# A change to a kernel

A Trainium2 kernel in raw Bass. Each change is traced through the code before it is run; then its result is given, and at the end why.

## The inputs

The reference program's inputs, by name, type and shape:

~~~text
x: float32 [16, 112, 256]
ctx_1024: float32 [16, 375, 256]
L0_xattn_Wq: float32 [256, 256]
L0_xattn_bq: float32 [256]
L0_xattn_Wk: float32 [256, 256]
L0_xattn_bk: float32 [256]
L0_xattn_Wv: float32 [256, 256]
L0_xattn_bv: float32 [256]
L0_ffn_w_router: float32 [256, 8]
L0_ffn_w_gating: float32 [256, 8]
L0_ffn_w_gate: float32 [8, 256, 1024]
L0_ffn_w_up: float32 [8, 256, 1024]
L0_ffn_w_down: float32 [8, 1024, 256]
~~~

## The kernel

This version passes the check below. Parts that the changes do not touch are left out, as marked.

~~~python
import concourse.bass as bass
from concourse import mybir
from contextlib import ExitStack
def xattn_ffn_kernel(nc, x, ctx, wq, bq, wk, bk, wv, bv, w_router, w_gating, w_gate, w_up, w_down, out):
    fp32, fp32r = mybir.dt.float32, mybir.dt.float32r
    ALU, ACT, AX = mybir.AluOpType, mybir.ActivationFunctionType, mybir.AxisListType
    B, TQ, D = x.shape
    TK = ctx.shape[1]
    E, _, F = w_gate.shape
    P = 128
    DK = D // P
    KT = 3
    KP = TK // KT
    SK = TK + TK % 2
    PAIRS = B // 2
    TP = 2 * TQ
    T = B * TQ
    CH = 4
    TC = T // CH
    BC = B // CH
    HALVES = 2
    FH = F // HALVES
    FT = FH // P
    STEPS = HALVES * CH * FT
    LAG = 2
    HS = 4
    SCALE = float(D) ** -0.5
    EPS = 1e-5
    TEMP = 0.1
    DMA = 16
# ... lines 31 to 36 left out
    cw_dram = nc.dram_tensor("cw_dram", (E, T), fp32).ap()
    es = ExitStack()
    with es:
        def sb(name, shape, dt=fp32):
            return es.enter_context(nc.sbuf_tensor(name, shape, dt))
        def sem(name):
            return es.enter_context(nc.semaphore(name))
        def at_least(engine, semaphore, count):
            if not isinstance(count, int) or count > 0:
                engine.wait_ge(semaphore, count)
# ... lines 47 to 73 left out
        ct_hi = sb("ct_hi", [P, 2, DK, SK], fp32r)
# ... lines 75 to 77 left out
        xt_lo = sb("xt_lo", [P, DK, TP], fp32r)
        q_hi = sb("q_hi", [P, DK, TP], fp32r)
        q_lo = sb("q_lo", [P, DK, TP], fp32r)
        pt_hi = sb("pt_hi", [KP, 2, KT, TQ], fp32r)
        pt_lo = sb("pt_lo", [KP, 2, KT, TQ], fp32r)
        st_hi = sb("st_hi", [P, DK, TP], fp32r)
        st_lo = sb("st_lo", [P, DK, TP], fp32r)
        bn1 = sb("bn1", [TQ, B, 6])
        mv1 = sb("mv1", [TQ, B, 2])
# ... lines 87 to 122 left out
        at0 = 4 * DK * D
        at_hi, at_lo = [hs_f[:, at0 + i * DK * TP:at0 + (i + 1) * DK * TP].rearrange("p (k n) -> p k n", k=DK)
                        for i in range(2)]
        wqk_raw = [sb(n, [P, DK, D]) for n in ("wq_raw", "wk_raw")]
        wv_raw = sb("wv_raw", [P, DK, D])
        act = sb("act", [P, 2, TC])
        hid = sb("hid", [P, 2, TC])
        ps = es.enter_context(nc.psum_tensor("ps", [P, 8, 512], fp32))
        ps_x = ps[:, 0, 0:DK * TP].rearrange("p (k t) -> p k t", k=DK)
        ps_qb = ps[0:TQ, 0, DK * TP:DK * TP + 4].rearrange("p (b n) -> p b n", b=2)
        ps_c = ps[:, 1:3, 0:TK]
        ps_s = [ps[0:TQ, 3 + b, 0:SK] for b in range(2)]
        ps_p = [ps[0:KP, 5 + b, 0:KT * TQ].rearrange("p (t q) -> p t q", t=KT) for b in range(2)]
        ps_a = ps[0:TQ, 5, :].rearrange("p (b n) -> p b n", b=2)
        ps_at = ps[:, 5, 0:DK * TP].rearrange("p (k t) -> p k t", k=DK)
        ps_o = ps[0:TQ, 6, :].rearrange("p (b n) -> p b n", b=2)
        ps_x2 = ps[:, 7, 0:DK * TP].rearrange("p (k t) -> p k t", k=DK)
        ps_l = ps[0:TQ, 7, DK * TP:DK * TP + 4 * E].rearrange("p (b n) -> p b n", b=2)
        ps_wt = [ps[:, 5 + i, :].rearrange("p (k n) -> p k n", k=DK) for i in range(2)]
        ps_m = ps[:, 3, :].rearrange("p (k n) -> p k n", k=DK)
        ps_b = ps[:, 4, 0:4 * DK].rearrange("p (a two) -> p a two", two=2)
        ps_c0 = ps[0:TQ, 4, 4 * DK:4 * DK + 1]
        ps_g = [ps[:, i, 0:TC] for i in range(2)]
        ps_u = [ps[:, 2 + i, 0:TC] for i in range(2)]
        ps_d = [ps[:, 4 + 2 * i:6 + 2 * i, 0:TC] for i in range(2)]
        ps_cw = ps[:, 6, 0:TQ]
        ps_y = [ps[0:TQ, 4 + 2 * i:6 + 2 * i, :] for i in range(2)]
        x_first, x_rest = sem("x_first"), sem("x_rest")
        weights_in, biases_in, router_in = sem("weights_in"), sem("biases_in"), sem("router_in")
        wv_in, bv_in = sem("wv_in"), sem("bv_in")
# ... lines 153 to 158 left out
        xt_ready, ct_ready, q_ready = sem("xt_ready"), sem("ct_ready"), sem("q_ready")
        scores_ready, pt_ready, mix_ready = sem("scores_ready"), sem("pt_ready"), sem("mix_ready")
        at_ready, o_ready, x2t_ready, logits_ready = sem("at_ready"), sem("o_ready"), sem("x2t_ready"), sem("logits_ready")
        xt_hi_done, ct_hi_done, q_hi_done, probs_done = sem("xt_hi_done"), sem("ct_hi_done"), sem("q_hi_done"), sem("probs_done")
        pt_hi_done, mix_done, at_hi_done, st_hi_done = sem("pt_hi_done"), sem("mix_done"), sem("at_hi_done"), sem("st_hi_done")
        xt_lo_done, ct_lo_done, q_lo_done, pt_lo_done = sem("xt_lo_done"), sem("ct_lo_done"), sem("q_lo_done"), sem("pt_lo_done")
        at_lo_done, st_lo_done = sem("at_lo_done"), sem("st_lo_done")
        stats1_done, xn_done = sem("stats1_done"), sem("xn_done")
        stats2_done, xn2_done = sem("stats2_done"), sem("xn2_done")
        top_done, top_all_done, neg_top_done, mass_inverted = sem("top_done"), sem("top_all_done"), sem("neg_top_done"), sem("mass_inverted")
        x1_done, logits_done = sem("x1_done"), sem("logits_done")
        norm_step, bias1_done, bias2_done = sem("norm_step"), sem("bias1_done"), sem("bias2_done")
        bv_added, cn_hi_done, cn_lo_done = sem("bv_added"), sem("cn_hi_done"), sem("cn_lo_done")
        ctx_in, nat_in, h_in_done = sem("ctx_in"), sem("nat_in"), sem("h_in_done")
        cw_step, lg_exp, cw_ready, cw_rows_ready, cw_rows_done, cw_stored = (
# ... lines 174 to 180 left out
        def inside(p):
            return not isinstance(p, int) or 0 <= p < PAIRS
        def three(w_high, w_low, m_high, m_low):
            return [(w_high, m_high), (w_high, m_low), (w_low, m_high)]
        def accumulate(dst, passes, first=True, last=True):
            for i, (w, m) in enumerate(passes):
                ins = nc.tensor.matmul(dst, w, m, start=first and i == 0, stop=last and i == len(passes) - 1)
            return ins
        def low(dst, src, high):
            return nc.vector.tensor_tensor(dst, src, high.bitcast(fp32), ALU.subtract)
        def half_weights(parts, half):
            gate = parts[:, half, 0, :].rearrange("p (k f) -> p k f", k=DK)
            up = parts[:, half, 1, :].rearrange("p (k f) -> p k f", k=DK)
            down = parts[:, half, 2, :].rearrange("p (t d) -> p t d", t=FT)
            return gate, up, down
# ... lines 196 to 198 left out
        def _(sp):
# ... lines 200 to 206 left out
            sp.dma_start(ctx_nat[:], ctx_v[0]).then_inc(nat_in, DMA)
            sp.dma_start(xs[:, 2:B, :], x_v[:, 2:B, :]).then_inc(x_rest, DMA)
            sp.dma_start(bv_all, bv[None, :].broadcast_to((TQ, D))).then_inc(bv_in, DMA)
            sp.dma_start(wv_raw[:], wv.rearrange("(k p) n -> p k n", p=P)).then_inc(wv_in, DMA)
            with nc.allow_non_contiguous_dma("a few short rows"):
                for i, src in enumerate((w_router, w_gating)):
                    sp.dma_start(wr_raw[:, :, i * E:(i + 1) * E], src.rearrange("(k p) n -> p k n", p=P)).then_inc(router_in, DMA)
            def load_ctx(p):
                sp.wait_ge(ct_ready, 2 * p)
                sp.dma_start(ctx_raw, ctx_v[p]).then_inc(ctx_in, DMA)
            def load_nat(p):
                sp.wait_ge(cn_lo_done, 2 * p)
                sp.dma_start(ctx_nat[:], ctx_v[p]).then_inc(nat_in, DMA)
            def keep_input(p):
                sp.wait_ge(st_hi_done, p + 1)
                sp.wait_ge(st_lo_done, p + 1)
                sp.dma_start(h_in_hi[:, :, bass.ds(p * TP, TP)].bitcast(fp32), st_hi[:, :, :].bitcast(fp32)).then_inc(h_in_done, DMA)
                sp.dma_start(h_in_lo[:, :, bass.ds(p * TP, TP)].bitcast(fp32), st_lo[:, :, :].bitcast(fp32)).then_inc(h_in_done, DMA)
            def load_weights(e, half):
                at_least(sp, w_done, 2 * e + half)
                for i, v in enumerate((gate_v, up_v)):
                    sp.dma_start(w_raw[:, i, :].rearrange("p (k f) -> p k f", k=DK), v[e, half]).then_inc(w_in, DMA)
                sp.dma_start(w_raw[:, 2, :].rearrange("p (t d) -> p t d", t=FT), down_v[e, half]).then_inc(w_in, DMA)
            def load_cw(e, c):
                sp.dma_start(cw_all[:, c * TC:(c + 1) * TC],
                             cw_dram[e, c * TC:(c + 1) * TC][None, :].broadcast_to((P, TC))).then_inc(cw_in[c], DMA)
            load_weights(0, 0)
            load_nat(1)
            load_ctx(1)
            load_ctx(2)
            load_nat(2)
            load_ctx(3)
            load_nat(3)
            with sp.Fori(2, PAIRS - 2) as p:
                load_ctx(p + 2)
                keep_input(p - 2)
                load_nat(p + 2)
            load_weights(0, 1)
            for p in range(PAIRS - 4, PAIRS):
                keep_input(p)
            sp.wait_ge(cw_rows_done, 1)
            sp.dma_start(cw_dram.rearrange("e (b t) -> (e b) t", t=TQ), cw_rows[:, :]).then_inc(cw_stored, DMA)
            sp.wait_ge(cw_stored, DMA)
            for c in range(CH):
                load_cw(0, c)
            with sp.Fori(0, E - 1) as e:
                load_weights(e + 1, 0)
                load_weights(e + 1, 1)
                for c in range(CH):
# ... lines 256 to 262 left out
        def _(pool):
# ... lines 264 to 275 left out
            def norm_terms(mv, var, root, shift, bias, n, steps, done):
                nc.gpsimd.tensor_tensor(var, mv[:, :, 1], eps_c[:, 0:n], ALU.add).then_inc(norm_step, 1)
                pool.wait_ge(norm_step, steps + 1)
                nc.gpsimd.tensor_tensor(root, var, power_c[:, 0:n], ALU.pow).then_inc(norm_step, 1)
                pool.wait_ge(norm_step, steps + 2)
                nc.gpsimd.tensor_tensor(shift, mv[:, :, 0], root, ALU.mult).then_inc(norm_step, 1)
                pool.wait_ge(norm_step, steps + 3)
                nc.gpsimd.tensor_tensor(bias, zero_c[:, 0:n], shift, ALU.subtract).then_inc(done, 1)
            def norm2_terms(p):
                pool.wait_ge(stats2_done, p + 1)
                norm_terms(mv2[:], var2[:], rstd2[:], shift2[:], bias2[:], 2, 3 * (p + 2), bias2_done)
            def low_ctx(p):
                for b in range(2):
                    pool.wait_ge(cn_hi_done, 2 * p + b + 1)
                    nc.gpsimd.tensor_tensor(cn_lo[:, bass.ds(p % 2, 1), b, :, :], ctx_nat[:, b, :].rearrange("p (s t d) -> p s t d", s=1, t=KT),
                                            cn_hi[:, bass.ds(p % 2, 1), b, :, :].bitcast(fp32), ALU.subtract).then_inc(cn_lo_done, 1)
            def add_bv(p):
                pool.wait_ge(xn_done, p + 1)
                for b in range(2):
                    rows = xs[:, bass.ds(2 * p + b, 1), :]
                    ins = nc.gpsimd.tensor_tensor(rows, rows, bv_all[:, None, :], ALU.add)
                ins.then_inc(bv_added, 1)
            def low_weights(e, half):
                n = 2 * e + half
                pool.wait_ge(w_hi_done, n + 1)
                for i, s in pieces:
                    ins = nc.gpsimd.tensor_tensor(w_lo[:, half, i, s], w_raw[:, i, s], w_hi[:, half, i, s].bitcast(fp32), ALU.subtract)
                ins.then_inc(w_done, 1)
            def pair(p):
                if inside(p - 2):
                    norm2_terms(p - 2)
                if inside(p + 1):
                    add_bv(p + 1)
                    low_ctx(p + 1)
            for i, rows in enumerate((slice(0, 2), slice(2, B))):
                pool.wait_ge(stats1_done, i + 1)
                norm_terms(mv1[:, rows], var1[:, rows], rstd1[:, rows], shift1[:, rows], bias1[:, rows],
                           rows.stop - rows.start, 3 * i, bias1_done)
                if i == 0:
                    low_ctx(0)
            pool.wait_ge(bv_in, DMA)
            add_bv(0)
            pair(0)
            low_weights(0, 0)
            pair(1)
            with pool.Fori(2, PAIRS - 2) as p:
                pair(p)
            for p in range(PAIRS - 2, PAIRS + 2):
                pair(p)
            def add_part(k, c):
                pool.wait_ge(part_done, k + 1)
                at_least(pool, acc_done, k - 2 * CH + 1)
                a = acc[:, :, c * TC:(c + 1) * TC]
                nc.gpsimd.tensor_tensor(a, a, part[:, c % 2, :, :], ALU.add).then_inc(acc_done, 1)
            def expert(e, first=False, last=False):
                if not first:
                    add_part(2 * CH * e - 1, CH - 1)
                low_weights(e, 1)
                if not first:
                    for c in range(CH):
                        add_part(2 * CH * e + c, c)
                if not last:
                    low_weights(e + 1, 0)
                for c in range(CH - 1):
                    add_part(2 * CH * e + CH + c, c)
# ... lines 341 to 345 left out
        def _(sc):
            def norm1(p):
                for b in range(2):
                    i = bass.ds(2 * p + b, 1)
                    ins = nc.scalar.activation(xn[:, b, :], xs[:, i, :], ACT.Identity, bias=bias1[:, i], scale=rstd1[:, i])
                ins.then_inc(xn_done, 1)
            def norm2(p):
                sc.wait_ge(bias2_done, p + 1)
                for b in range(2):
                    ins = nc.scalar.activation(xn2[:, b, :], xs[:, bass.ds(2 * p + b, 1), :], ACT.Identity,
                                               bias=bias2[:, b:b + 1], scale=rstd2[:, b:b + 1])
                ins.then_inc(xn2_done, 1)
            def xt_high(p):
                sc.wait_ge(xt_ready, p + 1)
                nc.scalar.copy(xt_hi[:], ps_x).then_inc(xt_hi_done, 1)
            def ct_high(p, b):
                sc.wait_ge(ct_ready, 2 * p + b + 1)
                nc.scalar.copy(ct_hi[:, b, :, 0:TK], ps_c).then_inc(ct_hi_done, 1)
            def q_high(p):
                sc.wait_ge(q_ready, p + 1)
                for j in range(DK):
                    ins = nc.scalar.activation(q_hi[:, j, :], ps_x[:, j, :], ACT.Identity, bias=qbias[:, j:j + 1])
                ins.then_inc(q_hi_done, 1)
            def exponentials(p):
                sc.wait_ge(neg_top_done, p + 1)
                for b in range(2):
                    nc.scalar.activation(probs[:, b, :], ps_s[b][:, 0:TK], ACT.Exp, bias=neg_top[:, b:b + 1],
                                         accum_out=mass[:, b:b + 1]).then_inc(probs_done, 1)
            def pt_high(p, b):
                sc.wait_ge(pt_ready, 2 * p + b + 1)
                nc.scalar.copy(pt_hi[:, b, :, :], ps_p[b]).then_inc(pt_hi_done, 1)
            def normalise(p):
                sc.wait_ge(mix_ready, p + 1)
                sc.wait_ge(mass_inverted, p + 1)
                for b in range(2):
                    ins = nc.scalar.activation(mix[:, b, :], ps_a[:, b, :], ACT.Identity, scale=inv_mass[:, b:b + 1])
                ins.then_inc(mix_done, 1)
            def at_high(p):
                sc.wait_ge(at_ready, p + 1)
                nc.scalar.copy(at_hi, ps_at).then_inc(at_hi_done, 1)
            def st_high(p):
                sc.wait_ge(x2t_ready, p + 1)
                at_least(sc, h_in_done, 2 * DMA * p)
                nc.scalar.copy(st_hi[:], ps_x2).then_inc(st_hi_done, 1)
            def cn_high(p):
                sc.wait_ge(nat_in, DMA * (p + 1))
                at_least(sc, mix_ready, p - 1)
                for b in range(2):
                    nc.scalar.copy(cn_hi[:, bass.ds(p % 2, 1), b, :, :],
                                   ctx_nat[:, b, :].rearrange("p (s t d) -> p s t d", s=1, t=KT)).then_inc(cn_hi_done, 1)
            def high_weights(e, half):
                n = 2 * e + half
                sc.wait_ge(w_in, 3 * DMA * (n + 1))
                at_least(sc, down_ready, CH * (n - 1))
                for i, s in pieces:
                    ins = nc.scalar.copy(w_hi[:, half, i, s], w_raw[:, i, s])
                ins.then_inc(w_hi_done, 1)
            for i, hi in enumerate((wqt_hi, wkt_hi)):
                sc.wait_ge(wt_ready, i + 1)
                nc.scalar.copy(hi, ps_wt[i]).then_inc(wt_hi_done, 1)
            sc.wait_ge(bias1_done, 1)
            norm1(0)
            ct_high(0, 0)
            xt_high(0)
            cn_high(0)
            sc.wait_ge(m_ready, 1)
            nc.scalar.mul(m_hi[:], ps_m, SCALE).then_inc(m_hi_done, 1)
            ct_high(0, 1)
            high_weights(0, 0)
            sc.wait_ge(vb_done, 1)
            q_high(0)
            sc.wait_ge(wv_in, DMA)
            nc.scalar.copy(wv_hi[:], wv_raw[:]).then_inc(wv_hi_done, 1)
            sc.wait_ge(router_in, 2 * DMA)
            nc.scalar.copy(wr_hi[:], wr_raw[:]).then_inc(wv_hi_done, 1)
            sc.wait_ge(bias1_done, 2)
            norm1(1)
            def pair(p):
                if inside(p - 1):
                    pt_high(p - 1, 0)
                    pt_high(p - 1, 1)
                if inside(p):
                    exponentials(p)
                if inside(p + 1):
                    xt_high(p + 1)
                    ct_high(p + 1, 0)
                if inside(p - 1):
                    normalise(p - 1)
                if inside(p - 2):
                    norm2(p - 2)
                if inside(p + 1):
                    ct_high(p + 1, 1)
                if inside(p - 1):
                    at_high(p - 1)
                if inside(p + 1):
                    cn_high(p + 1)
                    q_high(p + 1)
                if inside(p - 2):
                    st_high(p - 2)
                if inside(p + 2):
                    norm1(p + 2)
            pair(0)
            pair(1)
            with sc.Fori(2, PAIRS - 2) as p:
                pair(p)
            for p in range(PAIRS - 2, PAIRS + 2):
                pair(p)
            def expert(e, first=False, last=False):
                for s in range(STEPS):
                    n = STEPS * e + s
                    if first and s == LAG:
                        sc.wait_ge(cw_step, 2)
                        lgv = lg[:, :, :].rearrange("p (b two) e -> p b two e", two=2)
                        nc.scalar.activation(lgv[:, :, 0, :], lgv[:, :, 0, :], ACT.Exp)
                        nc.scalar.activation(lgv[:, :, 1, :], lgv[:, :, 1, :], ACT.Exp, scale=1.0 / TEMP).then_inc(lg_exp, 1)
                    if s == (2 * LAG if first else LAG):
                        high_weights(e, 1)
                    if s == STEPS // 2 + LAG and not last:
                        high_weights(e + 1, 0)
                    sc.wait_ge(gate_ready, n + 1)
                    at_least(sc, hid_done, n - 1)
                    nc.scalar.activation(act[:, s % 2, :], ps_g[s % 2], ACT.Silu).then_inc(act_done, 1)
                    sc.wait_ge(hid_done, n + 1)
# ... lines 469 to 474 left out
        def _(ve):
            def stats1(first, end):
                for b in range(first, end):
                    nc.vector.bn_stats(bn1[:, b, :], xs[:, b, :])
                nc.vector.drain()
                for b in range(first, end):
                    ins = nc.vector.bn_aggr(mv1[:, b, :], bn1[:, b, :])
                if end in (2, B):
                    ins.then_inc(stats1_done, 1)
            def xt_low(p):
                ve.wait_ge(xt_hi_done, p + 1)
                low(xt_lo[:], ps_x, xt_hi[:]).then_inc(xt_lo_done, 1)
            def ct_low(p, b):
                ve.wait_ge(ct_hi_done, 2 * p + b + 1)
                low(ct_lo[:, b, :, 0:TK], ps_c, ct_hi[:, b, :, 0:TK]).then_inc(ct_lo_done, 1)
            def q_low(p):
                ve.wait_ge(q_hi_done, p + 1)
                nc.vector.tensor_reduce(q_bk[:], ps_qb, AX.X, ALU.add)
                for j in range(DK):
                    ins = nc.vector.scalar_tensor_tensor(q_lo[:, j, :], ps_x[:, j, :], qbias[:, j:j + 1],
                                                         q_hi[:, j, :].bitcast(fp32), ALU.add, ALU.subtract)
                ins.then_inc(q_lo_done, 1)
            def maxima(p):
                for b in range(2):
                    ve.wait_ge(scores_ready, 2 * p + b + 1)
                    ins = nc.vector.tensor_reduce(top[:, b:b + 1], ps_s[b][:, 0:TK], AX.X, ALU.max)
                ins.then_inc(top_done, 1)
                ve.wait_ge(q_lo_done, p + 1)
                ve.wait_ge(top_done, p + 1)
                nc.vector.scalar_tensor_tensor(top_all[:], q_bk[:], c0[:, 0:1], top[:], ALU.add, ALU.add).then_inc(top_all_done, 1)
                ve.wait_ge(top_all_done, p + 1)
                nc.vector.scalar_tensor_tensor(neg_top[:], q_bk[:], c0[:, 0:1], top_all[:], ALU.add, ALU.subtract).then_inc(neg_top_done, 1)
            def pt_low(p, b):
                ve.wait_ge(pt_hi_done, 2 * p + b + 1)
                low(pt_lo[:, b, :, :], ps_p[b], pt_hi[:, b, :, :]).then_inc(pt_lo_done, 1)
            def invert_mass(p):
                ve.wait_ge(probs_done, 2 * p + 2)
                nc.vector.reciprocal(inv_mass[:], mass[:]).then_inc(mass_inverted, 1)
            def at_low(p):
                ve.wait_ge(at_hi_done, p + 1)
                low(at_lo, ps_at, at_hi).then_inc(at_lo_done, 1)
            def st_low(p):
                ve.wait_ge(st_hi_done, p + 1)
                low(st_lo[:], ps_x2, st_hi[:]).then_inc(st_lo_done, 1)
            def residual1(p):
                ve.wait_ge(o_ready, p + 1)
                ve.wait_ge(bv_added, p + 1)
                rows = xs[:, bass.ds(2 * p, 2), :]
                nc.vector.tensor_tensor(rows, rows, ps_o, ALU.add).then_inc(x1_done, 1)
            def stats2(p):
                ve.wait_ge(x1_done, p + 1)
                ve.wait_ge(o_ready, p + 1)
                for b in range(2):
                    ins = nc.vector.bn_stats(bn2[:, b, :], xs[:, bass.ds(2 * p + b, 1), :])
                nc.vector.drain()
                for b in range(2):
                    ins = nc.vector.bn_aggr(mv2[:, b, :], bn2[:, b, :])
                ins.then_inc(stats2_done, 1)
            def keep_logits(p):
                ve.wait_ge(logits_ready, p + 1)
                nc.vector.tensor_copy(logits[:, bass.ds(2 * p, 2), :], ps_l).then_inc(logits_done, 1)
            ve.wait_ge(x_first, DMA)
            stats1(0, 2)
            ve.wait_ge(biases_in, 2 * DMA)
            nc.vector.tensor_copy(b_split[:, :, :, 0], b_raw[:])
            nc.vector.tensor_tensor(bqk_prod[:], b_raw[:, 0, :], b_raw[:, 1, :], ALU.mult).then_inc(b_hi_done, 1)
            ve.wait_ge(b_hi_done, 1)
            low(b_split[:, :, :, 1], b_raw[:], b_split[:, :, :, 0]).then_inc(b_split_done, 1)
            for i, (hi, lo) in enumerate(((wqt_hi, wqt_lo), (wkt_hi, wkt_lo))):
                ve.wait_ge(wt_hi_done, i + 1)
                low(lo, ps_wt[i], hi).then_inc(wt_lo_done, 1)
            ct_low(0, 0)
            xt_low(0)
            ve.wait_ge(m_hi_done, 1)
            nc.vector.scalar_tensor_tensor(m_lo[:], ps_m, SCALE, m_hi[:].bitcast(fp32), ALU.mult, ALU.subtract).then_inc(m_lo_done, 1)
            ve.wait_ge(x_rest, DMA)
            stats1(2, 6)
            ve.wait_ge(vb_ready, 1)
            nc.vector.tensor_scalar(c0[:], ps_c0, SCALE, None, ALU.mult)
            nc.vector.tensor_reduce(vb_sum[:], ps_b, AX.X, ALU.add).then_inc(vb_summed, 1)
            ve.wait_ge(vb_summed, 1)
            nc.vector.tensor_scalar(qbias[:], vb_sum[:, 0:DK], SCALE, None, ALU.mult)
            nc.vector.tensor_scalar(v_split[:, :, 0], vb_sum[:, DK:2 * DK], SCALE, None, ALU.mult).then_inc(v_hi_done, 1)
            ve.wait_ge(v_hi_done, 1)
            nc.vector.scalar_tensor_tensor(v_split[:, :, 1], vb_sum[:, DK:2 * DK], SCALE, v_split[:, :, 0].bitcast(fp32),
                                           ALU.mult, ALU.subtract).then_inc(vb_done, 1)
            stats1(6, 10)
            ct_low(0, 1)
            stats1(10, B)
            q_low(0)
            ve.wait_ge(wv_hi_done, 2)
            low(wv_lo[:], wv_raw[:], wv_hi[:]).then_inc(wv_lo_done, 1)
            low(wr_lo[:], wr_raw[:], wr_hi[:]).then_inc(wv_lo_done, 1)
            def pair(p):
                if inside(p - 1):
                    invert_mass(p - 1)
                    pt_low(p - 1, 0)
                    pt_low(p - 1, 1)
                if inside(p):
                    maxima(p)
                if inside(p - 2):
                    stats2(p - 2)
                if inside(p + 1):
                    xt_low(p + 1)
                    ct_low(p + 1, 0)
                    ct_low(p + 1, 1)
                if inside(p - 1):
                    at_low(p - 1)
                if inside(p + 1):
                    q_low(p + 1)
                if inside(p - 2):
                    st_low(p - 2)
                if inside(p - 1):
                    residual1(p - 1)
                if inside(p - 2):
                    keep_logits(p - 2)
            pair(0)
            pair(1)
            with ve.Fori(2, PAIRS - 2) as p:
                pair(p)
            for p in range(PAIRS - 2, PAIRS + 2):
                pair(p)
            lv = logits[:, :, :].rearrange("p b (two e) -> p (b two) e", two=2)
            ve.wait_ge(logits_done, PAIRS)
            nc.vector.tensor_reduce(lg_top[:], lv, AX.X, ALU.max).then_inc(cw_step, 1)
            ve.wait_ge(cw_step, 1)
            nc.vector.tensor_tensor(lg[:], lv, lg_top[:, :, None].broadcast_to((TQ, 2 * B, E)), ALU.subtract).then_inc(cw_step, 1)
# ... lines 602 to 620 left out
            def expert(e, first=False, last=False):
                for s in range(STEPS + (LAG if last else 0)):
                    n = STEPS * e + s
                    if s < STEPS:
                        ve.wait_ge(act_done, n + 1)
                        ve.wait_ge(up_ready, n + 1)
                        at_least(ve, hid_hi_done, n - 1)
                        nc.vector.tensor_tensor(hid[:, s % 2, :], act[:, s % 2, :], ps_u[s % 2], ALU.mult).then_inc(hid_done, 1)
                        ve.wait_ge(hid_hi_done, n + 1)
# ... lines 630 to 636 left out
                    if turn is not None:
# ... lines 638 to 642 left out
                        if not fresh:
                            at_least(ve, acc_done, k - 2 - CH + 1)
                        dst = acc[:, :, c * TC:(c + 1) * TC] if fresh else part[:, c % 2, :, :]
                        nc.vector.tensor_tensor(dst, ps_d[c % 2], cw_all[:, None, c * TC:(c + 1) * TC].broadcast_to((P, DK, TC)),
# ... lines 647 to 654 left out
            def residual2(c):
                ve.wait_ge(y_ready, c + 1)
                rows = xs[:, c * BC:(c + 1) * BC, :].rearrange("p (k b) d -> p k (b d)", k=DK)
                nc.vector.tensor_tensor(rows, rows, ps_y[c % 2], ALU.add).then_inc(y_done, 1)
            expert(0, first=True)
            with ve.Fori(1, E - 1) as e:
                expert(e)
            expert(E - 1, last=True)
            residual2(CH - 1)
        @block.tensor
        def _(pe):
            def transpose_norm(p):
                pe.wait_ge(xn_done, p + 1)
                for b in range(2):
                    for k in range(DK):
                        ins = nc.tensor.transpose(ps_x[:, k, b * TQ:(b + 1) * TQ], xn[:, b, k * P:(k + 1) * P], ident[0:TQ, 0:TQ])
                ins.then_inc(xt_ready, 1)
            def transpose_ctx(p, b):
                pe.wait_ge(ctx_in, DMA * (p + 1))
                at_least(pe, ct_lo_done, 2 * p + b)
                for k in range(DK):
                    for t in range(KT):
                        at = t * D + k * P
                        ins = nc.tensor.transpose(ps_c[:, k, t * KP:(t + 1) * KP], ctx_raw[:, b, at:at + P], ident[0:KP, 0:KP])
                ins.then_inc(ct_ready, 1)
            def queries(p):
                pe.wait_ge(xt_lo_done, p + 1)
                for j in range(DK):
                    cols = slice(j * P, (j + 1) * P)
                    accumulate(ps_x[:, j, :], [t for k in range(DK) for t in
                                               three(m_hi[:, k, cols], m_lo[:, k, cols], xt_hi[:, k, :], xt_lo[:, k, :])])
                for b in range(2):
                    rows = slice(b * TQ, (b + 1) * TQ)
                    ins = accumulate(ps_qb[:, b, :], [(xt[:, k, rows], v_split[:, k, :]) for k in range(DK) for xt in (xt_hi, xt_lo)])
                ins.then_inc(q_ready, 1)
            def scores(p, b):
                if b == 0:
                    pe.wait_ge(q_lo_done, p + 1)
                pe.wait_ge(ct_lo_done, 2 * p + b + 1)
                rows = slice(b * TQ, (b + 1) * TQ)
                accumulate(ps_s[b], [t for k in range(DK) for t in
                                     three(q_hi[:, k, rows], q_lo[:, k, rows], ct_hi[:, b, k, :], ct_lo[:, b, k, :])]).then_inc(scores_ready, 1)
            def transpose_probs(p, b):
                pe.wait_ge(probs_done, 2 * p + b + 1)
                if b == 1:
                    at_least(pe, x1_done, p)
                for t in range(KT):
                    ins = nc.tensor.transpose(ps_p[b][:, t, :], probs[:, b, t * KP:(t + 1) * KP], ident[0:TQ, 0:TQ])
                ins.then_inc(pt_ready, 1)
            def mix_ctx(p):
                for b in range(2):
                    pe.wait_ge(pt_lo_done, 2 * p + b + 1)
                    pe.wait_ge(cn_lo_done, 2 * p + b + 1)
                    ins = accumulate(ps_a[:, b, :], [x for t in range(KT) for x in
                                                     three(pt_hi[:, b, t, :], pt_lo[:, b, t, :], cn_hi[:, p % 2, b, t, :], cn_lo[:, p % 2, b, t, :])])
                ins.then_inc(mix_ready, 1)
            def transpose_mix(p):
                pe.wait_ge(mix_done, p + 1)
                for b in range(2):
                    for k in range(DK):
                        ins = nc.tensor.transpose(ps_at[:, k, b * TQ:(b + 1) * TQ], mix[:, b, k * P:(k + 1) * P], ident[0:TQ, 0:TQ])
                ins.then_inc(at_ready, 1)
            def values(p):
                pe.wait_ge(at_lo_done, p + 1)
                for b in range(2):
                    rows = slice(b * TQ, (b + 1) * TQ)
                    ins = accumulate(ps_o[:, b, :], [t for k in range(DK) for t in
                                                     three(at_hi[:, k, rows], at_lo[:, k, rows], wv_hi[:, k, :], wv_lo[:, k, :])])
                ins.then_inc(o_ready, 1)
            def transpose_norm2(p):
                pe.wait_ge(xn2_done, p + 1)
                at_least(pe, logits_done, p)
                for b in range(2):
                    for k in range(DK):
                        ins = nc.tensor.transpose(ps_x2[:, k, b * TQ:(b + 1) * TQ], xn2[:, b, k * P:(k + 1) * P], ident[0:TQ, 0:TQ])
                ins.then_inc(x2t_ready, 1)
            def route(p):
                pe.wait_ge(st_lo_done, p + 1)
                for b in range(2):
                    rows = slice(b * TQ, (b + 1) * TQ)
                    ins = accumulate(ps_l[:, b, :], [t for k in range(DK) for t in
                                                     three(st_hi[:, k, rows], st_lo[:, k, rows], wr_hi[:, k, :], wr_lo[:, k, :])])
                ins.then_inc(logits_ready, 1)
            pe.wait_ge(consts_set, 1)
            pe.wait_ge(weights_in, 2 * DMA)
            for i in range(2):
                for et in range(DK):
                    for k in range(DK):
                        ins = nc.tensor.transpose(ps_wt[i][:, et, k * P:(k + 1) * P], wqk_raw[i][:, k, et * P:(et + 1) * P], ident[:])
                ins.then_inc(wt_ready, 1)
            transpose_ctx(0, 0)
            transpose_norm(0)
            pe.wait_ge(wt_lo_done, 2)
            for it in range(DK):
                cols = slice(it * P, (it + 1) * P)
                ins = accumulate(ps_m[:, it, :], [t for et in range(DK) for t in
                                                  three(wqt_hi[:, et, cols], wqt_lo[:, et, cols], wkt_hi[:, et, :], wkt_lo[:, et, :])])
            ins.then_inc(m_ready, 1)
            pe.wait_ge(b_split_done, 1)
            for i, ws in enumerate(((wkt_hi, wkt_lo), (wqt_hi, wqt_lo))):
                for j in range(DK):
                    cols = slice(j * P, (j + 1) * P)
                    accumulate(ps_b[:, i * DK + j, :], [(w[:, et, cols], b_split[:, i, et, :]) for et in range(DK) for w in ws])
            accumulate(ps_c0, [(ones[:], bqk_prod[:, et:et + 1]) for et in range(DK)]).then_inc(vb_ready, 1)
            transpose_ctx(0, 1)
            pe.wait_ge(m_lo_done, 1)
            pe.wait_ge(vb_done, 1)
            queries(0)
            def pair(p):
                if inside(p - 1):
                    transpose_probs(p - 1, 0)
                    transpose_probs(p - 1, 1)
                if inside(p):
                    scores(p, 0)
                    scores(p, 1)
                if inside(p + 1):
                    transpose_norm(p + 1)
                    transpose_ctx(p + 1, 0)
                if inside(p - 1):
                    mix_ctx(p - 1)
                if inside(p + 1):
                    transpose_ctx(p + 1, 1)
                if inside(p - 1):
                    transpose_mix(p - 1)
                if inside(p + 1):
                    queries(p + 1)
                if inside(p - 2):
                    transpose_norm2(p - 2)
                if inside(p - 1):
                    values(p - 1)
                if inside(p - 2):
                    route(p - 2)
            def gate_up(e, s, first=False):
                n = STEPS * e + s
                half, c, f = s // (CH * FT), s // FT % CH, s % FT
                gate_hi, up_hi, _ = half_weights(w_hi, half)
                gate_lo, up_lo, _ = half_weights(w_lo, half)
                cols, toks = slice(f * P, (f + 1) * P), slice(c * TC, (c + 1) * TC)
                if s % (CH * FT) == 0:
                    pe.wait_ge(w_done, 2 * e + half + 1)
                if first and half == 0 and f == 0:
                    pe.wait_ge(h_in_done, 2 * DMA * PAIRS // CH * (c + 1))
                at_least(pe, act_done, n - 1)
                accumulate(ps_g[s % 2], [t for k in range(DK) for t in
                                         three(gate_hi[:, k, cols], gate_lo[:, k, cols], h_in_hi[:, k, toks], h_in_lo[:, k, toks])]
                           ).then_inc(gate_ready, 1)
                at_least(pe, hid_done, n - 1)
                accumulate(ps_u[s % 2], [t for k in range(DK) for t in
                                         three(up_hi[:, k, cols], up_lo[:, k, cols], h_in_hi[:, k, toks], h_in_lo[:, k, toks])]
                           ).then_inc(up_ready, 1)
            def down(e, i, last=False):
# ... lines 806 to 809 left out
                if f == 0:
                    at_least(pe, part_done, 2 * CH * e + i // FT - 1)
                    if last and half == HALVES - 1 and c >= 2:
                        pe.wait_ge(y_done, c - 1)
# ... lines 814 to 820 left out
            def sum_rows(c):
                pe.wait_ge(acc_done, 2 * CH * E - 2 * CH + c + 1)
                for j in range(BC):
                    b, bank, at = c * BC + j, j * D // 512, j * D % 512
                    for d in range(DK):
                        ins = nc.tensor.transpose(ps_y[c % 2][:, bank, at + d * P:at + (d + 1) * P], acc[:, d, b * TQ:(b + 1) * TQ], ident[:])
                ins.then_inc(y_ready, 1)
            def expert(e, first=False, last=False):
                for s in range(STEPS + (LAG if last else 0)):
                    if s < STEPS and not (first and s < LAG):
                        gate_up(e, s, first)
                    if first and s == FT:
                        pe.wait_ge(cw_ready, 1)
                        pe.wait_ge(logits_done, PAIRS)
                        nc.tensor.transpose(ps_cw, cw_t[:, :, :].rearrange("p e b -> p (e b)"), ident[0:TQ, 0:TQ]).then_inc(cw_rows_ready, 1)
                    if first and s == LAG + FT:
# ... lines 837 to 864 left out
_INS = ['x', 'ctx_1024', 'L0_xattn_Wq', 'L0_xattn_bq', 'L0_xattn_Wk', 'L0_xattn_bk', 'L0_xattn_Wv', 'L0_xattn_bv',
        'L0_ffn_w_router', 'L0_ffn_w_gating', 'L0_ffn_w_gate', 'L0_ffn_w_up', 'L0_ffn_w_down']
def kernel(**inputs):
# ... lines 868 to 873 left out
    for name in _INS:
        a = _np.ascontiguousarray(inputs[name])
        arrays[f"in_{name}"] = a
        args.append(nc.dram_tensor(f"in_{name}", a.shape, _mybir.dt.from_np(a.dtype), kind="ExternalInput").ap())
    shape = tuple(inputs['x'].shape)
    args.append(nc.dram_tensor("out_dram", shape, _mybir.dt.from_np(_np.dtype('float32')), kind="ExternalOutput").ap())
# ... lines 880 to 882 left out
~~~

## The check

Each version is built for the chip and then run in the instruction-level simulator with its race detector on. The run must end, and the outputs must be finite and agree with the reference within bounds. A version can fail by a data race, a semaphore race, a deadlock, NaN or inf, wrong values, a read of memory that it has not written, or a refusal by the build. The simulator fills memory that was never written with NaN and refuses most reads of bytes that still belong to an earlier tile.

## Change 1, to the kernel above

~~~diff
--- before.py
+++ after.py
@@ -133,8 +133,8 @@
         ps_c = ps[:, 1:3, 0:TK]
         ps_s = [ps[0:TQ, 3 + b, 0:SK] for b in range(2)]
         ps_p = [ps[0:KP, 5 + b, 0:KT * TQ].rearrange("p (t q) -> p t q", t=KT) for b in range(2)]
-        ps_a = ps[0:TQ, 5, :].rearrange("p (b n) -> p b n", b=2)
-        ps_at = ps[:, 5, 0:DK * TP].rearrange("p (k t) -> p k t", k=DK)
+        ps_a = ps[0:TQ, 6, :].rearrange("p (b n) -> p b n", b=2)
+        ps_at = ps[:, 6, 0:DK * TP].rearrange("p (k t) -> p k t", k=DK)
         ps_o = ps[0:TQ, 6, :].rearrange("p (b n) -> p b n", b=2)
         ps_x2 = ps[:, 7, 0:DK * TP].rearrange("p (k t) -> p k t", k=DK)
         ps_l = ps[0:TQ, 7, DK * TP:DK * TP + 4 * E].rearrange("p (b n) -> p b n", b=2)
@@ -231,16 +231,16 @@
                 sp.dma_start(cw_all[:, c * TC:(c + 1) * TC],
                              cw_dram[e, c * TC:(c + 1) * TC][None, :].broadcast_to((P, TC))).then_inc(cw_in[c], DMA)
             load_weights(0, 0)
-            load_nat(1)
             load_ctx(1)
             load_ctx(2)
+            load_nat(1)
+            load_ctx(3)
             load_nat(2)
-            load_ctx(3)
-            load_nat(3)
             with sp.Fori(2, PAIRS - 2) as p:
                 load_ctx(p + 2)
+                load_nat(p + 1)
                 keep_input(p - 2)
-                load_nat(p + 2)
+            load_nat(PAIRS - 1)
             load_weights(0, 1)
             for p in range(PAIRS - 4, PAIRS):
                 keep_input(p)
@@ -306,13 +306,12 @@
                     norm2_terms(p - 2)
                 if inside(p + 1):
                     add_bv(p + 1)
-                    low_ctx(p + 1)
+                if inside(p):
+                    low_ctx(p)
             for i, rows in enumerate((slice(0, 2), slice(2, B))):
                 pool.wait_ge(stats1_done, i + 1)
                 norm_terms(mv1[:, rows], var1[:, rows], rstd1[:, rows], shift1[:, rows], bias1[:, rows],
                            rows.stop - rows.start, 3 * i, bias1_done)
-                if i == 0:
-                    low_ctx(0)
             pool.wait_ge(bv_in, DMA)
             add_bv(0)
             pair(0)
@@ -405,13 +404,11 @@
                 nc.scalar.copy(hi, ps_wt[i]).then_inc(wt_hi_done, 1)
             sc.wait_ge(bias1_done, 1)
             norm1(0)
-            ct_high(0, 0)
-            xt_high(0)
-            cn_high(0)
             sc.wait_ge(m_ready, 1)
             nc.scalar.mul(m_hi[:], ps_m, SCALE).then_inc(m_hi_done, 1)
+            xt_high(0)
+            ct_high(0, 0)
             ct_high(0, 1)
-            high_weights(0, 0)
             sc.wait_ge(vb_done, 1)
             q_high(0)
             sc.wait_ge(wv_in, DMA)
@@ -424,27 +421,28 @@
                 if inside(p - 1):
                     pt_high(p - 1, 0)
                     pt_high(p - 1, 1)
-                if inside(p):
-                    exponentials(p)
                 if inside(p + 1):
                     xt_high(p + 1)
                     ct_high(p + 1, 0)
-                if inside(p - 1):
-                    normalise(p - 1)
                 if inside(p - 2):
                     norm2(p - 2)
+                if inside(p):
+                    cn_high(p)
+                    exponentials(p)
+                if inside(p - 1):
+                    normalise(p - 1)
                 if inside(p + 1):
                     ct_high(p + 1, 1)
                 if inside(p - 1):
                     at_high(p - 1)
-                if inside(p + 1):
-                    cn_high(p + 1)
-                    q_high(p + 1)
                 if inside(p - 2):
                     st_high(p - 2)
+                if inside(p + 1):
+                    q_high(p + 1)
                 if inside(p + 2):
                     norm1(p + 2)
             pair(0)
+            high_weights(0, 0)
             pair(1)
             with sc.Fori(2, PAIRS - 2) as p:
                 pair(p)
@@ -522,8 +520,7 @@
                 rows = xs[:, bass.ds(2 * p, 2), :]
                 nc.vector.tensor_tensor(rows, rows, ps_o, ALU.add).then_inc(x1_done, 1)
             def stats2(p):
-                ve.wait_ge(x1_done, p + 1)
-                ve.wait_ge(o_ready, p + 1)
+                nc.vector.drain()
                 for b in range(2):
                     ins = nc.vector.bn_stats(bn2[:, b, :], xs[:, bass.ds(2 * p + b, 1), :])
                 nc.vector.drain()
@@ -543,12 +540,10 @@
             for i, (hi, lo) in enumerate(((wqt_hi, wqt_lo), (wkt_hi, wkt_lo))):
                 ve.wait_ge(wt_hi_done, i + 1)
                 low(lo, ps_wt[i], hi).then_inc(wt_lo_done, 1)
-            ct_low(0, 0)
-            xt_low(0)
             ve.wait_ge(m_hi_done, 1)
             nc.vector.scalar_tensor_tensor(m_lo[:], ps_m, SCALE, m_hi[:].bitcast(fp32), ALU.mult, ALU.subtract).then_inc(m_lo_done, 1)
-            ve.wait_ge(x_rest, DMA)
-            stats1(2, 6)
+            xt_low(0)
+            ct_low(0, 0)
             ve.wait_ge(vb_ready, 1)
             nc.vector.tensor_scalar(c0[:], ps_c0, SCALE, None, ALU.mult)
             nc.vector.tensor_reduce(vb_sum[:], ps_b, AX.X, ALU.add).then_inc(vb_summed, 1)
@@ -558,10 +553,12 @@
             ve.wait_ge(v_hi_done, 1)
             nc.vector.scalar_tensor_tensor(v_split[:, :, 1], vb_sum[:, DK:2 * DK], SCALE, v_split[:, :, 0].bitcast(fp32),
                                            ALU.mult, ALU.subtract).then_inc(vb_done, 1)
-            stats1(6, 10)
+            ve.wait_ge(x_rest, DMA)
+            stats1(2, 4)
             ct_low(0, 1)
-            stats1(10, B)
+            stats1(4, 6)
             q_low(0)
+            stats1(6, B)
             ve.wait_ge(wv_hi_done, 2)
             low(wv_lo[:], wv_raw[:], wv_hi[:]).then_inc(wv_lo_done, 1)
             low(wr_lo[:], wr_raw[:], wr_hi[:]).then_inc(wv_lo_done, 1)
@@ -570,22 +567,23 @@
                     invert_mass(p - 1)
                     pt_low(p - 1, 0)
                     pt_low(p - 1, 1)
+                if inside(p + 1):
+                    xt_low(p + 1)
+                    ct_low(p + 1, 0)
                 if inside(p):
                     maxima(p)
-                if inside(p - 2):
-                    stats2(p - 2)
-                if inside(p + 1):
-                    xt_low(p + 1)
-                    ct_low(p + 1, 0)
+                if inside(p + 1):
                     ct_low(p + 1, 1)
                 if inside(p - 1):
                     at_low(p - 1)
-                if inside(p + 1):
-                    q_low(p + 1)
                 if inside(p - 2):
                     st_low(p - 2)
                 if inside(p - 1):
                     residual1(p - 1)
+                if inside(p + 1):
+                    q_low(p + 1)
+                if inside(p - 1):
+                    stats2(p - 1)
                 if inside(p - 2):
                     keep_logits(p - 2)
             pair(0)
@@ -665,6 +663,7 @@
         def _(pe):
             def transpose_norm(p):
                 pe.wait_ge(xn_done, p + 1)
+                at_least(pe, q_lo_done, p)
                 for b in range(2):
                     for k in range(DK):
                         ins = nc.tensor.transpose(ps_x[:, k, b * TQ:(b + 1) * TQ], xn[:, b, k * P:(k + 1) * P], ident[0:TQ, 0:TQ])
@@ -702,9 +701,9 @@
                     ins = nc.tensor.transpose(ps_p[b][:, t, :], probs[:, b, t * KP:(t + 1) * KP], ident[0:TQ, 0:TQ])
                 ins.then_inc(pt_ready, 1)
             def mix_ctx(p):
-                for b in range(2):
-                    pe.wait_ge(pt_lo_done, 2 * p + b + 1)
-                    pe.wait_ge(cn_lo_done, 2 * p + b + 1)
+                pe.wait_ge(pt_lo_done, 2 * p + 2)
+                pe.wait_ge(cn_lo_done, 2 * p + 2)
+                for b in range(2):
                     ins = accumulate(ps_a[:, b, :], [x for t in range(KT) for x in
                                                      three(pt_hi[:, b, t, :], pt_lo[:, b, t, :], cn_hi[:, p % 2, b, t, :], cn_lo[:, p % 2, b, t, :])])
                 ins.then_inc(mix_ready, 1)
@@ -742,14 +741,14 @@
                     for k in range(DK):
                         ins = nc.tensor.transpose(ps_wt[i][:, et, k * P:(k + 1) * P], wqk_raw[i][:, k, et * P:(et + 1) * P], ident[:])
                 ins.then_inc(wt_ready, 1)
-            transpose_ctx(0, 0)
-            transpose_norm(0)
             pe.wait_ge(wt_lo_done, 2)
             for it in range(DK):
                 cols = slice(it * P, (it + 1) * P)
                 ins = accumulate(ps_m[:, it, :], [t for et in range(DK) for t in
                                                   three(wqt_hi[:, et, cols], wqt_lo[:, et, cols], wkt_hi[:, et, :], wkt_lo[:, et, :])])
             ins.then_inc(m_ready, 1)
+            transpose_norm(0)
+            transpose_ctx(0, 0)
             pe.wait_ge(b_split_done, 1)
             for i, ws in enumerate(((wkt_hi, wkt_lo), (wqt_hi, wqt_lo))):
                 for j in range(DK):
@@ -764,22 +763,22 @@
                 if inside(p - 1):
                     transpose_probs(p - 1, 0)
                     transpose_probs(p - 1, 1)
+                if inside(p + 1):
+                    transpose_norm(p + 1)
+                    transpose_ctx(p + 1, 0)
                 if inside(p):
                     scores(p, 0)
                     scores(p, 1)
-                if inside(p + 1):
-                    transpose_norm(p + 1)
-                    transpose_ctx(p + 1, 0)
                 if inside(p - 1):
                     mix_ctx(p - 1)
                 if inside(p + 1):
                     transpose_ctx(p + 1, 1)
-                if inside(p - 1):
-                    transpose_mix(p - 1)
-                if inside(p + 1):
-                    queries(p + 1)
                 if inside(p - 2):
                     transpose_norm2(p - 2)
+                if inside(p - 1):
+                    transpose_mix(p - 1)
+                if inside(p + 1):
+                    queries(p + 1)
                 if inside(p - 1):
                     values(p - 1)
                 if inside(p - 2):
~~~

### Trace

1. Hunks in order.
- `ps_a` and `ps_at` move from bank 5 to bank 6, beside `ps_p[1]` and `ps_o`.
- SP loads: `load_nat` comes later, as `load_nat(p + 1)` in the loop (`nat_in`, `cn_lo_done`, `ctx_nat`).
- Pool: `low_ctx(p)` instead of `low_ctx(p + 1)`; the early `low_ctx(0)` goes.
- Scalar prologue: `m_hi`, then `xt_high(0)` and `ct_high(0, 0)`; `high_weights(0, 0)` moves after `pair(0)`; `cn_high(0)` moves into it.
- Scalar `pair`: `xt_high(p + 1)` and `ct_high(p + 1, 0)` now precede `exponentials(p)`; `cn_high(p)`; `q_high` after `st_high`.
- `stats2`: two waits become `nc.vector.drain()`.
- Vector prologue: `m_lo` first, and `stats1` is split differently.
- Vector `pair`: `xt_low` and `ct_low(p + 1, 0)` before `maxima(p)`; `stats2(p - 1)` after `q_low`.
- `transpose_norm` gains `at_least(pe, q_lo_done, p)`.
- `mix_ctx`: both waits stand ahead of both groups.
- Tensor prologue: `transpose_norm(0)` and `transpose_ctx(0, 0)` follow `ps_m`.
- Tensor `pair`: `transpose_norm(p + 1)` and `transpose_ctx(p + 1, 0)` precede `scores(p, *)`; `transpose_norm2` moves up.

2. Bank 6. Can `mix_ctx(p)` destroy `ps_p[1]` while it is being read? It waits for `pt_lo_done` at 2p+2; for p=0 that is 2, after both `pt_low` reads, each of which follows its `pt_high`. `ps_at` is written after `mix_done`, so `normalise` has read `ps_a`. `ps_o` is written after `at_lo_done`. The next `transpose_probs(p, 1)` waits for `x1_done` at p, after `residual1(p - 1)` read `ps_o`. Bank 5 now holds only `ps_p[0]` in the pair phase, and the previous `mix_ctx` waited for its readers. The bank move closes at those waits.

3. Loads. `load_nat(1)` waits for `cn_lo_done` 2, from `low_ctx(0)` in pool `pair(0)`, fed by `cn_high(0)` in scalar `pair(0)`, whose own wait is `nat_in` 16; the `ct_high(1, 0)` ahead of it needs `load_ctx(1)`, which SP issues before `load_nat(1)`. `load_ctx(3)` waits for `ct_ready` 6; tensor `pair(1)` reaches it through `mix_ctx(0)`, which needs `cn_lo_done` 2. In the trip p=2, `load_nat(3)` needs 6, from `low_ctx(2)`, whose data `load_nat(2)` brought. The loop ends at `load_nat(PAIRS - 2)` and the added call brings the last pair. `keep_input(p - 2)` comes after it, but `cn_high(p)` precedes `st_high(p - 2)` in scalar `pair(p)`, and `st_high(p - 2)` needs only `keep_input(p - 3)`. No cycle.

4. Slot reuse of `cn_hi` and `cn_lo`. `cn_high(p)` waits for `mix_ready` at p-1, meaning `mix_ctx(p - 2)` is finished; slot p%2 is free. `low_ctx(p)` waits for `cn_hi_done`, so it inherits that order.

5. `stats2`. Does the drain stand in for `x1_done`? `residual1(p - 1)` and `stats2(p - 1)` are both on Vector, with `q_low` between them. The Trainium skill's PSUM page says a drain waits for the engine to go fully idle, so the `xs` rows are written before `bn_stats`. Can `mv2` be overwritten while Pool still reads it? `st_low(p - 2)` runs first in the same `pair` and waits for `st_hi_done` p-1, which follows `x2t_ready`, `xn2_done` and `bias2_done` of pair p-2. Pool's reads are over. This closes at `ve.wait_ge(st_hi_done, p + 1)`.

6. Prologue. The Tensor order `ps_m`, `transpose_norm(0)`, `transpose_ctx(0, 0)` matches the Scalar order `m_hi`, `xt_high(0)`, `ct_high(0, 0)` and the Vector order `m_lo`, `xt_low(0)`, `ct_low(0, 0)`. `transpose_ctx(0, 1)` waits for `ct_lo_done` 1, which comes before Vector's `vb_ready` wait. `stats1(6, B)` still gives the second `stats1_done`. `ps_m` in bank 3 is read before the `m_lo_done` wait that precedes `queries(0)` and `scores(0, 0)`. What regions lines 87 to 122 alias is left out; no guess is made.

7. `ps_x`. `transpose_norm(p + 1)` no longer follows the `q_lo_done` wait in `scores(p, 0)`. The new line waits for `q_lo_done` at p+1, after `q_high(p)` and `q_low(p)` have read bank 0. For p=0 that is 1, from the prologue's `q_low(0)`. `xt_hi` is safe too: `xt_high(1)` follows `xt_ready` 2, and `queries(0)` completed earlier on Tensor. That page says matmuls start and complete in program order. Closed.

8. `ct_hi` is the other buffer crossed by the same move. It is `sb("ct_hi", [P, 2, DK, SK], fp32r)`, and its second index is `b`, with no pair parity. The writer is `nc.scalar.copy(ct_hi[:, b, :, 0:TK], ps_c)` behind `sc.wait_ge(ct_ready, 2 * p + b + 1)`. The reader is `scores(p, b)`, taking `ct_hi[:, b, k, :]`. Does anything keep `ct_high(p + 1, 0)` after `scores(p, 0)`?
- Before the change, `scores(0, 0)` and `scores(0, 1)` preceded `transpose_ctx(1, 0)` on Tensor, so `ct_ready` 3 implied that both had finished.
- Now Tensor `pair(0)` runs `transpose_norm(1)`, then `transpose_ctx(1, 0)` (waits `ctx_in` 32 and `ct_lo_done` 2, both reachable), which raises `ct_ready` to 3. Then `scores(0, 0)` waits for `q_lo_done` 1 and `ct_lo_done` 1, already met.
- Scalar `pair(0)` runs `xt_high(1)` and `ct_high(1, 0)`. The latter waits only for `ct_ready` 3 and then writes `ct_hi[:, 0]`. Its only earlier waits are `xt_ready` 2 and prologue waits, none from `scores(0, 0)`. `exponentials(0)`, whose `neg_top_done` wait would imply the scores, now comes after it.
So the Scalar write of pair 1's context and the Tensor read of pair 0's context in the same bytes are unordered.

9. Does the low part differ? `ct_low(p + 1, 0)` writes `ct_lo[:, b, :, 0:TK]` after `ct_hi_done` 3, and now runs before `maxima(0)`, whose `scores_ready` wait used to sit in front. `scores(0, 0)` reads `ct_lo[:, b, k, :]`. The same missing order stands there. For b=1 it closes: `transpose_ctx(p + 1, 1)` is still after `scores(p, 1)` on Tensor, so `ct_ready` covers `ct_high(p + 1, 1)`.

10. A middle trip, p=2: `transpose_ctx(3, 0)` raises `ct_ready` to 7, `ct_high(3, 0)` waits for 7, and `scores(2, 0)` comes after the transpose. The hazard recurs on every trip up to the last pair that has a successor.

11. Other ordering. `residual1(p - 1)` before `q_low(p + 1)` needs `values(p - 1)`, which needs `queries(p + 1)` and `at_low(p - 1)`, both reachable. `norm2(p - 2)` before `cn_high(p)` needs `stats2(p - 2)`, which ran in Vector `pair(p - 1)`. `transpose_norm2(p - 2)` needs `logits_done` p-2, from the previous Vector pair. No deadlock appears ahead of the race.

12. Forecast: the new waits cover `ps_x` and bank 6, but no wait covers `ct_hi[:, 0]` and `ct_lo[:, 0]`. The first fault met is the unordered `ct_high(1, 0)` write against the `scores(0, 0)` read, present on every schedule. Wrong scores would follow from it, but the race detector should report the conflict first.

Verdict before the run: it fails with a data race (chance of passing: 3 in 100).

### Result

The version failed with a data race.

~~~text
RaceCondition: Single-core race (core 0)
WRITE(ct_hi) without proper synchronization with prior op READ(ct_hi) which is PE instruction #87, but this WRITE is only synchronized with PE instructions through #84.
Prior Instruction I-2661 :  PE Matmult out=[dt.float32@ps_set+1536:[[4096, 112], [1, 376]]] in=[dt.float32r@ct_hi_set:[[1504, 128], [1, 376]], dt.float32r@q_lo_set:[[448, 128], [1, 112]]] start_tensor_calc=False stop_tensor_calc=False tile_size=(128, 128) tile_position=(0, 0) 
Current Instruction I-570 : ACT TensorCopy wait:S[ct_ready]>=3 out=[dt.float32r@ct_hi_set:[[1504, 128], [376, 2], [1, 375]]] in=[dt.float32@ps_set+512:[[4096, 128], [512, 2], [1, 375]]]  update:S[ct_hi_done]++1
~~~

## Trying a fix

Steps 8 and 9 found it: the `ct_ready` >= 3 write of `ct_hi` is `ct_high(1, 0)`, and PE #87, writing bank 3 (`ps_set+1536`), is in `scores(0, 0)`. PE is ordered only through #84. `ct_high` must wait for those scores; `ct_low` inherits the order.

~~~diff
--- before.py
+++ after.py
@@ -360,4 +360,5 @@
             def ct_high(p, b):
                 sc.wait_ge(ct_ready, 2 * p + b + 1)
+                at_least(sc, scores_ready, 2 * p + b - 1)
                 nc.scalar.copy(ct_hi[:, b, :, 0:TK], ps_c).then_inc(ct_hi_done, 1)
             def q_high(p):
~~~

`ct_high(p + 1, 0)` now waits for `scores_ready` 2p+1, the end of `scores(p, 0)`; `ct_low` follows through `ct_hi_done`. Those scores need only the previous pair's `q_lo_done` and `ct_lo_done`, so no cycle arises. Later increments come in Tensor order, so no semaphore race is expected. Both buffers are covered for both values of b. The remaining risk is a second fault that this race hid, such as an alias or an early `gate_up` in left-out lines. Chance of passing: 86 in 100.

The patched version passed the check.

The run confirms that the wait in `ct_high` closes the race in the simulator; the patched version was not run on a chip. It cures the fault and keeps the early `transpose_ctx(p + 1, 0)`, but gives up the overlap of `ct_high(p + 1, 0)` with `scores(p, 0)`. For b=1 the wait adds nothing. "Those scores need only the previous pair's" is too narrow: pair 0 uses the prologue's, and Tensor's queue puts waits ahead, none of which needs `ct_high(p + 1, 0)`, so the conclusion that no cycle arises stands.

## Why change 1 failed

The rule is from the code: a semaphore raised by an earlier Tensor instruction says nothing about later ones. The earlier kernel issued both scores before `transpose_ctx(p + 1, 0)`, so `ct_ready` covered their reads of `ct_hi` and `ct_lo`.

A chip would be exposed as well: the engines run in parallel and synchronize only through semaphores, so pair 1's context can replace pair 0's during its scores (not run).

The trace in hindsight. The forecast before the first run was right. Step 8 decided it, by finding no wait that puts the `ct_hi` write after the scores. The counts hold on recount: `ctx_in` 32, `ct_lo_done` 2, `ct_ready` 3 and, in the middle trip, 7. The `ct_lo` race of step 9 is not in the message but follows from the code; in the patched version `ct_low` waits for `ct_hi_done`, which `ct_high` raises only after its wait for `scores_ready`. The patched version keeps the bank move, the later loads and the drain in `stats2`, and its pass agrees with steps 2, 3 and 5 in the simulator only. Step 6 left the aliasing in omitted lines open.

To carry over. When a producer's transpose is moved ahead of the matmuls that read the previous contents of a single-slot SBUF buffer, check whether the semaphore it raises was also the only proof that those reads had finished. Do this for every buffer crossed by the move, the high and low parts alike, even where a new wait guards another one.
